# A change to a kernel

A Trainium2 kernel in Tile for eight cores. Each change is traced through the code before it is run; then its result is given, and at the end why.

## The reference

~~~python
import numpy as np
import jax
import jax.numpy as jnp
def _softmax(x, axis=-1):
    return jax.nn.softmax(x, axis=axis)
def _gelu(x):
    return jax.nn.gelu(x, approximate=True)
def _silu(x):
    return jax.nn.silu(x)
def _sigmoid(x):
    return jax.nn.sigmoid(x)
def _layernorm(x, axis=-1, eps=1e-05):
    m = jnp.mean(x, axis=axis, keepdims=True)
    v = jnp.var(x, axis=axis, keepdims=True)
    return (x - m) / jnp.sqrt(v + eps)
def _scatter_add(tgt, idx, src, axis=0):
    return tgt.at[idx].add(src)
def _segment_sum(src, seg, n):
    return jax.ops.segment_sum(src, seg, n)
kernel_name = 'mk_adj_ffn_d1_adj_r2_20ecc3'
def setup_float32(seed: int=0):
    np.random.seed(seed)
    _w = jnp.asarray
    def _rec_inputs():
        import jax
        import jax.numpy as jnp
        _gk = jax.random.key(0)
        x = -0.0005207 + 1.001 * jax.random.normal(jax.random.fold_in(_gk, 1), (128, 128, 128), jnp.float32)
        _w = (1.0 + jnp.arange(128, dtype=jnp.float32)) ** (-0.5)
        _w = _w / _w.mean()
        _pij = jnp.clip(0.03125 * _w[:, None] * _w[None, :], 0.0, 1.0)
        _a = jax.random.uniform(jax.random.fold_in(_gk, 2), (128, 128, 128)) < _pij
        _a = jnp.logical_or(_a, jnp.swapaxes(_a, -1, -2))
        _a = jnp.logical_or(_a, jnp.eye(128, dtype=bool))
        _af = _a.astype(jnp.float32)
        _af = _af * jax.random.uniform(jax.random.fold_in(_gk, 3), (128, 128, 128), jnp.float32, 0.05, 1)
        adj = _af
        return (x, adj)
    x, adj = _rec_inputs()
    def _L0_gnn_setup():
        import jax, jax.numpy as jnp
        import numpy as np
        EPS = 1e-07
        key = jax.random.key(0)
        k1, k2, k3, k4, k5 = jax.random.split(key, 5)
        B, L, D, U = (8, 512, 128, 128)
        seq_data = jax.random.normal(k1, (B, L, D), dtype=jnp.float32)
        graph = jax.random.uniform(k2, (B, L, L), dtype=jnp.float32)
        scale = 1.0 / np.sqrt(D)
        e_weight = jax.random.normal(k3, (D, U), dtype=jnp.float32) * scale
        Wx = jax.random.normal(k4, (U, U), dtype=jnp.float32) * scale
        Wh = jax.random.normal(k5, (U, U), dtype=jnp.float32) * scale
        b = jnp.zeros((U,), dtype=jnp.float32)
        return {'seq_data': seq_data, 'graph': graph, 'e_weight': e_weight, 'Wx': Wx, 'Wh': Wh, 'b': b}
    _L0_gnn_all = _L0_gnn_setup()
    _L0_gnn_in = {k: v for k, v in _L0_gnn_all.items() if k in ('e_weight', 'Wx', 'Wh', 'b')}
    del _L0_gnn_all
    def _L0_ffn_setup():
        import jax, jax.numpy as jnp
        import numpy as np
        B, S, H, F, E, K = (8, 2048, 128, 256, 16, 2)
        EPS = 1e-05
        key = jax.random.key(0)
        ks = jax.random.split(key, 9)
        sc = 0.02
        return {'x': jax.random.normal(ks[0], (B, S, H), dtype=jnp.float32), 'gate_w': jax.random.normal(ks[1], (H, E), dtype=jnp.float32) * sc, 'gate_b': jnp.zeros((E,), dtype=jnp.float32), 'w1': jax.random.normal(ks[2], (E, H, F), dtype=jnp.float32) * sc, 'b1': jnp.zeros((E, F), dtype=jnp.float32), 'w2': jax.random.normal(ks[3], (E, F, H), dtype=jnp.float32) * sc, 'b2': jnp.zeros((E, H), dtype=jnp.float32), 'gamma': jnp.ones((H,), dtype=jnp.float32), 'beta': jnp.zeros((H,), dtype=jnp.float32)}
    _L0_ffn_all = _L0_ffn_setup()
    _L0_ffn_in = {k: v for k, v in _L0_ffn_all.items() if k in ('gate_w', 'gate_b', 'w1', 'b1', 'w2', 'b2', 'gamma', 'beta')}
    del _L0_ffn_all
    return {'x': x, 'adj': adj, 'L0_gnn_e_weight': _L0_gnn_in['e_weight'], 'L0_gnn_Wx': _L0_gnn_in['Wx'], 'L0_gnn_Wh': _L0_gnn_in['Wh'], 'L0_gnn_b': _L0_gnn_in['b'], 'L0_ffn_gate_w': _L0_ffn_in['gate_w'], 'L0_ffn_gate_b': _L0_ffn_in['gate_b'], 'L0_ffn_w1': _L0_ffn_in['w1'], 'L0_ffn_b1': _L0_ffn_in['b1'], 'L0_ffn_w2': _L0_ffn_in['w2'], 'L0_ffn_b2': _L0_ffn_in['b2'], 'L0_ffn_gamma': _L0_ffn_in['gamma'], 'L0_ffn_beta': _L0_ffn_in['beta']}
def reference_float32(x, adj, L0_gnn_e_weight, L0_gnn_Wx, L0_gnn_Wh, L0_gnn_b, L0_ffn_gate_w, L0_ffn_gate_b, L0_ffn_w1, L0_ffn_b1, L0_ffn_w2, L0_ffn_b2, L0_ffn_gamma, L0_ffn_beta):
    import jax
    import jax.numpy as jnp
    def _L0_gnn_ref(seq_data, graph, e_weight, Wx, Wh, b):
        import jax, jax.numpy as jnp
        import numpy as np
        EPS = 1e-07
        beta = jnp.einsum('bld,du->blu', seq_data, e_weight)
        norm = jnp.maximum(jnp.sum(graph, axis=2), EPS)
        beta = beta / norm[:, :, None]
        agg = jnp.einsum('blu,blm->bmu', beta, graph)
        B, L, U = agg.shape
        h0 = jnp.zeros((B, U), dtype=agg.dtype)
        def step(h, x):
            h = jnp.tanh(x @ Wx + h @ Wh + b)
            return (h, h)
        _, ys = jax.lax.scan(step, h0, jnp.swapaxes(agg, 0, 1))
        return jnp.swapaxes(ys, 0, 1)
    def _L0_ffn_ref(x, gate_w, gate_b, w1, b1, w2, b2, gamma, beta):
        import jax, jax.numpy as jnp
        import numpy as np
        B, S, H, F, E, K = (8, 2048, 128, 256, 16, 2)
        EPS = 1e-05
        gate_logits = x @ gate_w + gate_b
        topk_vals, topk_idx = jax.lax.top_k(gate_logits, K)
        topk_w = jax.nn.softmax(topk_vals, axis=-1)
        h = jax.nn.relu(jnp.einsum('bsh,ehf->bsef', x, w1) + b1)
        expert_out = jnp.einsum('bsef,efh->bseh', h, w2) + b2
        sel = jnp.take_along_axis(expert_out, topk_idx[:, :, :, None], axis=2)
        moe = jnp.sum(topk_w[..., None] * sel, axis=2)
        y = x + moe
        mu = jnp.mean(y, axis=-1, keepdims=True)
        var = jnp.var(y, axis=-1, keepdims=True)
        return (y - mu) / jnp.sqrt(var + EPS) * gamma + beta
    x = x + _L0_gnn_ref(_layernorm(x, axis=-1), adj, L0_gnn_e_weight, L0_gnn_Wx, L0_gnn_Wh, L0_gnn_b)
    x = x + _L0_ffn_ref(_layernorm(x, axis=-1), L0_ffn_gate_w, L0_ffn_gate_b, L0_ffn_w1, L0_ffn_b1, L0_ffn_w2, L0_ffn_b2, L0_ffn_gamma, L0_ffn_beta)
    return x
_drawn_inputs = setup_float32
def setup_float32(seed=0):
    import zlib
    import numpy as np
    out = dict(_drawn_inputs(seed))
    spreads = {'L0_gnn_b': (0.0, 0.1),
     'L0_ffn_gate_b': (0.0, 0.1),
     'L0_ffn_b1': (0.0, 0.8),
     'L0_ffn_b2': (0.0, 0.267),
     'L0_ffn_gamma': (1.0, 0.2),
     'L0_ffn_beta': (0.0, 0.1)}
    factors = {'L0_ffn_w1': 3.836, 'L0_ffn_w2': 3.031}
    for name, (base, spread) in spreads.items():
        noise = np.random.default_rng([zlib.crc32(name.encode()), seed]).standard_normal(out[name].shape)
        drawn = base * np.exp(spread * noise) if base else spread * noise
        out[name] = jnp.asarray(drawn.astype(out[name].dtype))
    for name, factor in factors.items():
        out[name] = (out[name] * factor).astype(out[name].dtype)
    return out
def setup_inputs():
    return {k: jnp.asarray(v).astype(jnp.bfloat16) for k, v in setup_float32(0).items()}
def reference(**inputs):
    out = reference_float32(**{k: v.astype(jnp.float32) for k, v in inputs.items()})
    return jax.tree.map(lambda v: v.astype(jnp.bfloat16), out)
~~~

## The kernel

This version passes the check below.

~~~python
import contextlib
from concourse import mybir, masks
import concourse.bass as bass
BF = mybir.dt.bfloat16
F32 = mybir.dt.float32
ALU = mybir.AluOpType
ACTF = mybir.ActivationFunctionType
ENG = mybir.EngineType
NB = 16
L = 128
D = 128
NE = 16
S = 8
NCH = L // S
SP_ = 32
NA = 10
NXP = 5
NSEM = 16
def input_shard_spec():
    cores = ("core_a", "core_b", "hbm")
    return {"x": (cores, None, None), "adj": (cores, None, None)}
def kernel(tc, ins, outs):
    nc = tc.nc
    x, adj = ins["x"], ins["adj"]
    out = outs[0]
    st = contextlib.ExitStack()
    with st:
        st.enter_context(tc.manual_schedule())
        cst = st.enter_context(tc.tile_pool(name="cst", bufs=1))
        wk = st.enter_context(tc.tile_pool(name="wk", bufs=3))
        big = st.enter_context(tc.tile_pool(name="big", bufs=3))
        hp = st.enter_context(tc.tile_pool(name="hp", bufs=5))
        dr = st.enter_context(tc.tile_pool(name="dr", bufs=3, space=bass.MemoryType.DRAM))
        ppx = st.enter_context(tc.tile_pool(name="ppx", bufs=2, space=bass.MemoryType.PSUM))
        ppz = st.enter_context(tc.tile_pool(name="ppz", bufs=3, space=bass.MemoryType.PSUM))
        ppo = st.enter_context(tc.tile_pool(name="ppo", bufs=2, space=bass.MemoryType.PSUM))
        ppt = st.enter_context(tc.tile_pool(name="ppt", bufs=1, space=bass.MemoryType.PSUM))
        x_l = cst.tile([128, NB, D], BF, name="x_l")
        g_l = cst.tile([128, NB, L], BF, name="g_l")
        ew = cst.tile([128, 128], BF, name="ew")
        wx = cst.tile([128, 128], BF, name="wx")
        wh = cst.tile([128, 128], BF, name="wh")
        bvec = cst.tile([128, 1], BF, name="bvec")
        gw = cst.tile([128, NE], BF, name="gw")
        b2 = cst.tile([128, D], BF, name="b2")
        gam = cst.tile([128, D], BF, name="gam")
        bet = cst.tile([128, D], BF, name="bet")
        gbt = cst.tile([128, NE], BF, name="gbt")
        w1 = cst.tile([128, NE, 256], BF, name="w1")
        w1a = cst.tile([128, NE, 256], BF, name="w1a")
        x_t = cst.tile([128, NCH, D], BF, name="x_t")
        w2 = cst.tile([128, NE, 2, D], BF, name="w2")
        def ld_x(c):
            def f():
                nc.sync.dma_start(out=x_t[:, c, :], in_=x[:, c * S:(c + 1) * S, :].rearrange("b t d -> b (t d)"))
            return f
        for q in range(4):
            bs = slice(q * 4, q * 4 + 4)
            nc.sync.dma_start(out=x_l[:, bs, :], in_=x[bs].rearrange("b l d -> l b d"))
            nc.sync.dma_start(out=g_l[:, bs, :], in_=adj[bs].rearrange("b l d -> l b d"))
        nc.scalar.dma_start(out=ew[:], in_=ins["L0_gnn_e_weight"][:, :])
        nc.scalar.dma_start(out=wx[:], in_=ins["L0_gnn_Wx"][:, :])
        warm = cst.tile([128, 1], F32, name="warm")
        nc.vector.memset(warm[:], 0.0)
        nc.scalar.activation(warm[:], warm[:], ACTF.Tanh)
        nc.sync.dma_start(out=wh[:], in_=ins["L0_gnn_Wh"][:, :])
        nc.sync.dma_start(out=bvec[:], in_=ins["L0_gnn_b"][:].rearrange("(p o) -> p o", o=1))
        nc.sync.dma_start(out=w1[:], in_=ins["L0_ffn_w1"].rearrange("e h f -> h e f"))
        nc.sync.dma_start(out=gw[:], in_=ins["L0_ffn_gate_w"][:, :])
        for c in range(4):
            ld_x(c)()
        nc.sync.dma_start(out=w1a[127:128, :, :], in_=ins["L0_ffn_b1"].rearrange("(o e) f -> o e f", o=1))
        nc.sync.dma_start(out=gbt[:], in_=ins["L0_ffn_gate_b"][:].partition_broadcast(128))
        nc.sync.dma_start(out=bet[:], in_=ins["L0_ffn_beta"][:].partition_broadcast(128))
        nc.sync.dma_start(out=w2[:], in_=ins["L0_ffn_w2"].rearrange("e (a p) h -> p e a h", p=128))
        nc.vector.memset(b2[:], 0.0)
        nc.sync.dma_start(out=b2[0:NE, :], in_=ins["L0_ffn_b2"][:, :])
        nc.sync.dma_start(out=gam[:], in_=ins["L0_ffn_gamma"][:].partition_broadcast(128))
        for c in range(4, NCH):
            ld_x(c)()
        idf = cst.tile([128, 128], F32, name="idf")
        masks.make_identity(nc, idf[:])
        half = cst.tile([128, 4], F32, name="half")
        nc.gpsimd.memset(half[:], 0.5)
        nhalf = cst.tile([128, 1], F32, name="nhalf")
        nc.gpsimd.memset(nhalf[:], -0.5)
        h0 = cst.tile([128, NB], BF, name="h0")
        nc.vector.memset(h0[:], 0.0)
        ones = cst.tile([128, 512], BF, name="ones")
        nc.vector.memset(ones[:], 1.0)
        Gp = [cst.tile([128, 128], BF, name=f"Gp{i}") for i in range(2)]
        xa = [cst.tile([128, 128], BF, name=f"xa{i}") for i in range(2)]
        for i in range(2):
            nc.vector.memset(Gp[i][:], 0.0)
            nc.vector.memset(xa[i][:], 1.0)
        cmat = cst.tile([128, 128], BF, name="cmat")
        nc.vector.tensor_scalar(cmat[:], idf[:], 1.0 / 128, None, ALU.subtract)
        idb = cst.tile([128, 128], BF, name="idb")
        nc.vector.tensor_copy(idb[:], idf[:])
        amat = cst.tile([128, 128], BF, name="amat")
        nc.gpsimd.affine_select(out=amat[:], in_=idb[:], compare_op=ALU.is_ge, fill=-1.0, base=126,
                                pattern=[[0, 128]], channel_multiplier=-1)
        rmat = cst.tile([128, 128], BF, name="rmat")
        nc.vector.tensor_copy(rmat[:], idb[:])
        nc.vector.memset(rmat[:, 127:128], -1.0)
        nc.gpsimd.affine_select(out=rmat[:], in_=rmat[:], compare_op=ALU.is_ge, fill=0.0, base=126,
                                pattern=[[0, 128]], channel_multiplier=-1)
        bdiag = cst.tile([128, 128], BF, name="bdiag")
        igh = cst.tile([128, 128 + NE], BF, name="igh")
        nc.vector.tensor_copy(igh[:, 0:128], idf[:])
        gl = cst.tile([128, NE], BF, name="gl")
        W = cst.tile([128, 128], BF, name="W")
        xT = cst.tile([128, NCH, 128], BF, name="xT")
        P_sb = cst.tile([128, L, NB], BF, name="P_sb")
        def rsq(o, v):
            nc.gpsimd.tensor_scalar(o, v, 1e-5, None, ALU.add)
            nc.gpsimd.tensor_tensor(o, o, nhalf[:], ALU.pow)
        pst = {}
        def fuse_w():
            p_e = ppt.tile([128, 128], F32, name="pt", tag="pt")
            nc.tensor.matmul(p_e[:], lhsT=ew[:], rhs=cmat[:], start=True, stop=True)
            ewT = cst.tile([128, 128], BF, name="ewT")
            nc.scalar.copy(ewT[:], p_e[:])
            p_w = ppt.tile([128, 128], F32, name="pt", tag="pt")
            nc.tensor.matmul(p_w[:], lhsT=ewT[:], rhs=wx[:], start=True, stop=True)
            nc.scalar.copy(W[:], p_w[:])
        def prep_stats(q):
            mv = wk.tile([128, 4, 2], F32, name="mv", bufs=4)
            sums = wk.tile([128, 4], F32, name="sums", bufs=4)
            rs = wk.tile([128, 4], F32, name="rs", bufs=4)
            pst[q] = mv, sums, rs
            stt = wk.tile([128, 4, 6], F32, name="stt", bufs=4)
            for j in range(4):
                nc.vector.bn_stats(stt[:, j, :], x_l[:, q * 4 + j, :])
            for j in range(4):
                nc.vector.bn_aggr(mv[:, j, :], stt[:, j, :])
            nc.gpsimd.tensor_scalar(rs[:], mv[:, :, 1], 1e-5, None, ALU.add)
            nc.gpsimd.tensor_tensor(rs[:], rs[:], half[:], ALU.pow)
            for j in range(4):
                junk = wk.tile([128, L], BF, name="junk")
                nc.scalar.activation(junk[:], g_l[:, q * 4 + j, :], ACTF.Copy, accum_out=sums[:, j:j + 1])
        def prep_agg(q):
            bs = slice(q * 4, q * 4 + 4)
            mv, sums, rs = pst[q]
            ri = wk.tile([128, 4], F32, name="ri", bufs=4)
            nc.vector.scalar_tensor_tensor(ri[:], sums[:], 1e-7, rs[:], ALU.max, ALU.mult)
            rr = wk.tile([128, 4], F32, name="rr", bufs=4)
            nc.vector.reciprocal(rr[:], ri[:])
            pz = ppz.tile([128, 4, 128], F32, name="pz", tag="pz")
            xs = wk.tile([128, 4, D], BF, name="xs", bufs=4)
            nc.vector.tensor_tensor(xs[:], x_l[:, bs, :], rr[:].unsqueeze(2).to_broadcast([128, 4, D]), ALU.mult)
            for j in range(4):
                nc.tensor.matmul(pz[:, j, :], lhsT=xs[:, j, :], rhs=g_l[:, q * 4 + j, :], start=True, stop=True)
            if q < 3:
                nc.scalar.copy(P_sb[:, :, bs], pz[:].rearrange("p b m -> p m b"))
            else:
                nc.scalar.copy(P_sb[:, 0:SP_, bs], pz[:, :, 0:SP_].rearrange("p b m -> p m b"))
                nc.vector.tensor_copy(P_sb[:, SP_:, bs], pz[:, :, SP_:].rearrange("p b m -> p m b"))
        yT = {}
        psx = {}
        def scan_bias(k):
            def f():
                p = ppx.tile([128, SP_, NB], F32, name="px", tag="px")
                psx[k] = p
                nc.tensor.matmul(p[:], lhsT=bdiag[:], rhs=ones[:], start=True, stop=False, skip_group_check=True)
            return f
        def scan_pre(k, lo=0, hi=SP_):
            def f():
                nc.tensor.matmul(psx[k][:, lo:hi, :], lhsT=W[:], rhs=P_sb[:, k * SP_ + lo:k * SP_ + hi, :],
                                 start=False, stop=False, skip_group_check=True)
            return f
        prep_stats(0)
        prep_stats(1)
        fuse_w()
        prep_agg(0)
        prep_stats(2)
        prep_agg(1)
        prep_stats(3)
        nc.vector.tensor_scalar(bdiag[:], idf[:], bvec[:, 0:1], None, ALU.mult)
        scan_bias(0)()
        prep_agg(2)
        prep_agg(3)
        units = []
        def add(key, fn):
            units.append((key, len(units), fn))
        def aug_gate():
            p = ppt.tile([128, NE], F32, name="pt", tag="pt")
            nc.tensor.matmul(p[:], lhsT=cmat[:], rhs=gw[:], start=True, stop=True)
            nc.vector.tensor_copy(igh[:, 128:], p[:])
            nc.vector.tensor_tensor(gl[:], p[:], igh[:, 128:], ALU.subtract)
        augp = {}
        def aug_w1(e):
            def f():
                augp[e] = ppz.tile([128, 256], F32, name="pz", tag="pz")
                nc.tensor.matmul(augp[e][:], lhsT=amat[:], rhs=w1[:, e, :], start=True, stop=True)
            return f
        def aug_w1b(e):
            def f():
                nc.scalar.copy(w1a[0:127, e, :], augp[e][0:127, :])
            return f
        def tr_x(i):
            def f():
                p = ppz.tile([128, 4, 128], BF, name="pz", tag="pz")
                for j in range(4):
                    nc.tensor.transpose(p[:, j, :], x_t[:, 4 * i + j, :], idb[:])
                nc.vector.tensor_copy(xT[:, 4 * i:4 * i + 4, :], p[:])
            return f
        def scan_step(t):
            def f():
                c, tl = divmod(t, S)
                if tl == 0:
                    yT[c] = big.tile([128, NB, S], BF, name="yT", bufs=5)
                if t == 0:
                    hprev = h0[:]
                else:
                    pc, ptl = divmod(t - 1, S)
                    hprev = yT[pc][:, :, ptl]
                ps = psx[t // SP_][:, t % SP_, :]
                nc.tensor.matmul(ps, lhsT=wh[:], rhs=hprev, start=False, stop=True, skip_group_check=True)
            return f
        def scan_act(t):
            def f():
                c, tl = divmod(t, S)
                nc.scalar.activation(yT[c][:, :, tl], psx[t // SP_][:, t % SP_, :], ACTF.Tanh)
            return f
        TF = 5.0
        G8 = TF / 8
        ev = [dr.tile([8, 128, D], BF, name=f"ev{c}", bufs=1) for c in range(NCH)]
        osb = [cst.tile([128, D], BF, name=f"osb{c}") for c in range(NCH)]
        env = {c: {} for c in range(NCH)}
        cc = st.enter_context(tc.collective(replica_groups=[list(range(8))],
                                            shared_outs=[e[:] for e in ev], sems=NSEM))
        def stage_a(c, ab):
            e_ = env[c]
            def a0():
                p = ppt.tile([128, 128 + NE], F32, name="pt", tag="pt")
                yf = yT[c][:].rearrange("p b t -> p (b t)")
                pg = p[:, 128:]
                nc.tensor.matmul(p[:], lhsT=yf, rhs=igh[:], start=True, stop=False, skip_group_check=True)
                nc.tensor.matmul(pg, lhsT=yf, rhs=gl[:], start=False, stop=False, skip_group_check=True)
                nc.tensor.matmul(pg, lhsT=xT[:, c, :], rhs=igh[:, 128:], start=False, stop=False, skip_group_check=True)
                nc.tensor.matmul(pg, lhsT=xT[:, c, :], rhs=gl[:], start=False, stop=True, skip_group_check=True)
                e_["p"] = p
            def a1():
                x1 = e_["x1"] = wk.tile([128, D], F32, name="x1", bufs=3)
                nc.vector.tensor_tensor(x1[:], e_["p"][:, 0:128], x_t[:, c, :], ALU.add)
            def a1b():
                pg = e_["pg"] = wk.tile([128, NE], F32, name="pg")
                nc.scalar.copy(pg[:], e_["p"][:, 128:])
            def a2():
                stt = e_["st"] = wk.tile([128, 6], F32, name="st1")
                nc.vector.bn_stats(stt[:], e_["x1"][:])
            def a3():
                mv = e_["mv"] = wk.tile([128, 2], F32, name="mv1")
                nc.vector.bn_aggr(mv[:], e_["st"][:])
            def a4():
                r = e_["r"] = wk.tile([128, 1], F32, name="r1")
                rsq(r[:], e_["mv"][:, 1:2])
            def a4b():
                e_["x1b"] = wk.tile([128, D], F32, name="x1b", bufs=6)
                nc.gpsimd.tensor_tensor(e_["x1b"][:], e_["x1"][:], bet[:], ALU.add)
            def a5():
                lg = e_["lg"] = wk.tile([128, NE], F32, name="lg")
                nc.vector.scalar_tensor_tensor(lg[:], e_["pg"][:], e_["r"][:, 0:1], gbt[:], ALU.mult, ALU.add)
            def a6():
                mx = e_["mx"] = wk.tile([128, 8], F32, name="mx")
                nc.vector.max(mx[:], e_["lg"][:])
            def a7():
                nc.vector.tensor_scalar(xa[c % 2][:, 0:127], e_["x1"][:, 0:127], e_["mv"][:, 0:1], e_["r"][:, 0:1],
                                        ALU.subtract, ALU.mult)
            def a8():
                ctr = e_["ctr"] = wk.tile([128, 1], F32, name="ctr")
                mx = e_["mx"]
                nc.vector.tensor_scalar(ctr[:], mx[:, 0:1], mx[:, 1:2], -0.5, ALU.add, ALU.mult)
            def a9():
                msk = e_["msk"] = wk.tile([128, NE], F32, name="msk")
                nc.vector.tensor_scalar(msk[:], e_["lg"][:], e_["mx"][:, 1:2], 0.5, ALU.is_ge, ALU.mult)
            def a10():
                th = e_["th"] = wk.tile([128, NE], F32, name="th")
                nc.scalar.activation(th[:], e_["lg"][:], ACTF.Tanh, bias=e_["ctr"][:, 0:1])
            def a11():
                nc.vector.scalar_tensor_tensor(Gp[c % 2][:, 0:NE], e_["th"][:], 1.0, e_["msk"][:], ALU.add, ALU.mult)
            def a12():
                p2 = ppt.tile([128, 128], BF, name="pt", tag="pt")
                nc.tensor.transpose(p2[:], xa[c % 2][:], idb[:])
                e_["p2"] = p2
            def a13():
                e_["xaT"] = big.tile([128, 128], BF, name="xaT", bufs=5)
                nc.scalar.copy(e_["xaT"][:], e_["p2"][:])
            def a14():
                p = ppt.tile([128, 128], BF, name="pt", tag="pt")
                nc.tensor.transpose(p[:], Gp[c % 2][:], idb[:])
                e_["p3"] = p
            def a15():
                e_["GT"] = big.tile([128, 128], BF, name="GT", bufs=5)
                nc.vector.tensor_copy(e_["GT"][:], e_["p3"][:])
            def a16():
                wbc = e_["wbc"] = big.tile([128, NE, 128], BF, name="wbc", bufs=3)
                scr = dr.tile([NE, 128], BF, name="scr")
                nc.sync.dma_start(out=scr[:], in_=e_["GT"][0:NE, :])
                nc.sync.dma_start(out=wbc[:].rearrange("p e t -> p (e t)"),
                                  in_=scr[:].rearrange("e t -> (e t)").partition_broadcast(128))
            fast = ((0.05, a0), (0.4, a1), (0.38, a1b), (0.65, a2), (0.95, a3), (1.15, a4), (1.9, a4b), (2.1, a5),
                    (2.35, a6), (2.4, a7), (2.7, a8), (2.75, a9), (2.95, a10), (2.9, a12), (3.2, a13), (3.4, a11),
                    (3.6, a14), (3.8, a15), (4.1, a16))
            slots = ((0.7, a0), (2.0, a1), (1.15, a1b), (2.35, a2), (2.87, a3), (3.1, a4), (8.1, a4b), (4.4, a5),
                     (4.75, a6), (4.9, a7), (5.32, a8), (5.5, a9), (6.05, a10), (5.6, a12), (6.4, a13), (7.15, a11),
                     (7.6, a14), (8.05, a15), (8.4, a16))
            for (d, f), (ds, _) in zip(fast, slots):
                add(ab + d if c < 3 else ab + G8 * (ds - 0.3), f)
        def XS(c, i):
            def f():
                if i == 0:
                    env[c]["xs"] = big.tile([128, NA, 128], BF, name="xse", bufs=3)
                en, a, b = ((nc.gpsimd, 0, 2), (nc.gpsimd, 2, NXP), (nc.vector, NXP, NA))[i]
                en.tensor_tensor(env[c]["xs"][:, a:b, :], env[c]["wbc"][:, a:b, :],
                                 env[c]["xaT"][:].unsqueeze(1).to_broadcast([128, b - a, 128]), ALU.mult)
            return f
        ga = []
        for i in range(0, NA, 2):
            ga.append(("A", [(i, 0), (i, 1), (i + 1, 0), (i + 1, 1)]))
        d0 = NA
        gd = [("D", [(d0 + k, 0) for k in range(4)]), ("D", [(d0 + k, 1) for k in range(4)]),
              ("D", [(d0 + 4, 0), (d0 + 5, 0), (d0 + 4, 1), (d0 + 5, 1)])]
        groups = [gd[0], ga[0], gd[1], ga[1], ga[2], gd[2], ga[3], ga[4]]
        def Z(c, g, k):
            def f():
                kind, blk = groups[g]
                e_ = env[c]
                if k == 0:
                    e_["pz", g] = ppz.tile([128, 4, 128], F32, name="pz", tag="pz")
                    e_["h", g] = hp.tile([128, 4, 128], BF, name="h")
                pz, h = e_["pz", g], e_["h", g]
                lo, hi = 2 * k, 2 * k + 2
                for j in range(lo, hi):
                    e, f_ = blk[j]
                    rhs = e_["xaT"][:] if kind == "D" else e_["xs"][:, e, :]
                    nc.tensor.matmul(pz[:, j, :], lhsT=w1a[:, e, f_ * 128:(f_ + 1) * 128], rhs=rhs,
                                     start=True, stop=True)
            return f
        def RELU(c, g, k):
            def f():
                kind, blk = groups[g]
                e_ = env[c]
                pz, h = e_["pz", g], e_["h", g]
                e0 = blk[0][0]
                if kind == "A":
                    nc.scalar.activation(h[:, 2 * k:2 * k + 2, :], pz[:, 2 * k:2 * k + 2, :], ACTF.Relu)
                elif blk[0][1] != blk[3][1]:
                    nc.vector.scalar_tensor_tensor(h[:, 2 * k:2 * k + 2, :], pz[:, 2 * k:2 * k + 2, :], 0.0,
                                                   e_["wbc"][:, e0:e0 + 2, :], ALU.max, ALU.mult)
                elif k == 0:
                    nc.vector.scalar_tensor_tensor(h[:], pz[:], 0.0, e_["wbc"][:, e0:e0 + 4, :], ALU.max, ALU.mult)
            return f
        def M2(c, g, k):
            def f():
                kind, blk = groups[g]
                e_ = env[c]
                if g == 0 and k == 0:
                    e_["po"] = ppo.tile([128, D], F32, name="po")
                po = e_["po"][:]
                if g == 0 and k == 0:
                    nc.tensor.matmul(po, lhsT=e_["GT"][:], rhs=b2[:], start=True, stop=False, skip_group_check=True)
                    nc.tensor.matmul(po, lhsT=e_["xaT"][:], rhs=rmat[:], start=False, stop=False,
                                     skip_group_check=True)
                h = e_["h", g]
                for j in (2 * k, 2 * k + 1):
                    e, f_ = blk[j]
                    nc.tensor.matmul(po, lhsT=h[:, j, :], rhs=w2[:, e, f_, :],
                                     start=False, stop=(g == 7 and j == 3), skip_group_check=True)
            return f
        def stage_o(c, lb):
            e_ = env[c]
            def l0():
                y2 = e_["y2"] = wk.tile([128, D], F32, name="y2")
                nc.scalar.copy(y2[:], e_["po"][:])
            def l1():
                stt = e_["st2"] = wk.tile([128, 6], F32, name="st2")
                nc.vector.bn_stats(stt[:], e_["y2"][:])
            def l2():
                mv = e_["mv2"] = wk.tile([128, 2], F32, name="mv2")
                nc.vector.bn_aggr(mv[:], e_["st2"][:])
            def l3():
                r = e_["r2"] = wk.tile([128, 1], F32, name="r2")
                rsq(r[:], e_["mv2"][:, 1:2])
            def l4():
                o1 = e_["o1"] = wk.tile([128, D], F32, name="o1")
                nc.vector.scalar_tensor_tensor(o1[:], e_["y2"][:], e_["mv2"][:, 0:1], gam[:],
                                               ALU.subtract, ALU.mult)
            def l5():
                nc.vector.scalar_tensor_tensor(osb[c][:], e_["o1"][:], e_["r2"][:, 0:1], e_["x1b"][:],
                                               ALU.mult, ALU.add)
            for d, f in ((11.3, l0), (12.0, l1), (12.62, l2), (13.7, l4), (13.3, l3), (15.3, l5), (16.4, SEND(c)),
                         (24.5, STORE(c))):
                add(lb + G8 * d, f)
        pend = {}
        def SEND(c):
            def f():
                k = c * NSEM // NCH
                pend[k] = pend.get(k, 0) + cc.remote_dma_broadcast_einops(
                    ev[c][:], osb[c][:], remote_sem=cc.sems[k], repeat="R p f -> S R p f")
                if c == NCH - 1 or (c + 1) * NSEM // NCH != k:
                    cc.wait_inc(cc.sems[k], pend[k], acquire=[ev[d][:] for d in range(NCH) if d * NSEM // NCH == k])
            return f
        def STORE(c):
            def f():
                nc.sync.dma_start(out=out[:, c * S:(c + 1) * S, :].rearrange("n t d -> n (t d)"),
                                  in_=ev[c][:].rearrange("r (b t) d -> (r b) (t d)", t=S))
            return f
        T0 = 0.455
        f0 = S * T0 + 9.8
        n0 = int(f0 / T0)
        def slot(x):
            return f0 + G8 * x
        def ts(n):
            if n <= n0:
                return n * T0
            return slot((n - n0) * 21.47 / 24 if n < n0 + 24 else n - n0 - 2.53)
        add(-0.5, scan_pre(0, 0, 8))
        add(-0.1, scan_pre(0, 8, SP_))
        add(-0.05, aug_gate)
        for i in range(4):
            add(-0.06 + i * 4.5, tr_x(i))
        for i in range(16):
            add(ts(i) + 0.05, aug_w1((i + 10) % 16))
            add(ts(i) + 0.32, aug_w1b((i + 10) % 16))
        for k in range(1, L // SP_):
            add(ts(k * SP_) - 6, scan_bias(k))
            add(ts(k * SP_) - 5, scan_pre(k))
        for t in range(L):
            add(ts(t), scan_step(t))
            add(ts(t) + (0.2 if t <= n0 else 0.41 * G8), scan_act(t))
        for c in range(NCH):
            fb = f0 + c * TF
            ab = ts((c + 1) * S) + 0.35 * c if c < 3 else ts(c * S + 7) + 0.83 * G8
            stage_a(c, ab)
            for i in range(2):
                add(fb - G8 * (1.2 - i if c < 3 else 3.55 - 2.15 * i), XS(c, i))
            add(fb - 0.25 * G8, XS(c, 2))
            for g in range(8):
                for k in range(2):
                    add(fb + G8 * (g + 1.02 + 0.42 * k), RELU(c, g, k))
                    add(fb + G8 * (g + k / 2), Z(c, g, k))
                    add(fb + G8 * (g + 3.25 + k / 2), M2(c, g, k))
            stage_o(c, fb)
        units.sort(key=lambda u: (u[0], u[1]))
        for _, _, fn in units:
            fn()
~~~

## The check

Each version is built for the chip and then run in the instruction-level simulator with its race detector on. The run must end, and the outputs must be finite and agree with the reference within bounds. A version can fail by a data race, a semaphore race, a deadlock, NaN or inf, wrong values, a read of memory that it has not written, or a refusal by the build. The simulator fills memory that was never written with NaN and refuses most reads of bytes that still belong to an earlier tile. Tile gives a tile its slot at its first write; tiles of one tag take their slots in the order in which the code first writes them, while other ready work may be reordered; a deadlock over slots is found when the kernel is built. The race detector takes semaphore waits and drains, with what follows from them, as order. Queue order serves between TensorE's matmuls and transposes, except in the row-tile case below; on another engine it does not order a compute instruction's write after an earlier compute instruction's read, whatever the distance. It also counts as data races, when nothing orders them, two engines on one PSUM bank and 32-partition quadrant, reads included; two matmuls from different row tiles of one tiling mode into one bank and quadrant; and two Pool instructions in which different Q7 cores both read or both write the same 16 partitions, the cores being counted from each operand's start partition. A wait on an engine's compute instruction covers its earlier compute instructions. Most reads of SBUF or PSUM bytes last written under another tensor's name are refused, padding included.

## Change 1, to the kernel above

~~~diff
--- before.py
+++ after.py
@@ -76,7 +76,7 @@
         nc.vector.memset(b2[:], 0.0)
         nc.sync.dma_start(out=b2[0:NE, :], in_=ins["L0_ffn_b2"][:, :])
         nc.sync.dma_start(out=gam[:], in_=ins["L0_ffn_gamma"][:].partition_broadcast(128))
-        for c in range(4, NCH):
+        for c in range(4, 8):
             ld_x(c)()
         idf = cst.tile([128, 128], F32, name="idf")
         masks.make_identity(nc, idf[:])
@@ -300,10 +300,10 @@
                 nc.sync.dma_start(out=scr[:], in_=e_["GT"][0:NE, :])
                 nc.sync.dma_start(out=wbc[:].rearrange("p e t -> p (e t)"),
                                   in_=scr[:].rearrange("e t -> (e t)").partition_broadcast(128))
-            fast = ((0.05, a0), (0.4, a1), (0.38, a1b), (0.65, a2), (0.95, a3), (1.15, a4), (1.9, a4b), (2.1, a5),
+            fast = ((0.05, a0), (0.4, a1), (0.64, a1b), (0.65, a2), (0.95, a3), (1.15, a4), (1.9, a4b), (2.1, a5),
                     (2.35, a6), (2.4, a7), (2.7, a8), (2.75, a9), (2.95, a10), (2.9, a12), (3.2, a13), (3.4, a11),
                     (3.6, a14), (3.8, a15), (4.1, a16))
-            slots = ((0.7, a0), (2.0, a1), (1.15, a1b), (2.35, a2), (2.87, a3), (3.1, a4), (8.1, a4b), (4.4, a5),
+            slots = ((0.7, a0), (2.0, a1), (3.05, a1b), (2.35, a2), (2.87, a3), (3.1, a4), (8.1, a4b), (4.4, a5),
                      (4.75, a6), (4.9, a7), (5.32, a8), (5.5, a9), (6.05, a10), (5.6, a12), (6.4, a13), (7.15, a11),
                      (7.6, a14), (8.05, a15), (8.4, a16))
             for (d, f), (ds, _) in zip(fast, slots):
@@ -420,7 +420,9 @@
         add(-0.1, scan_pre(0, 8, SP_))
         add(-0.05, aug_gate)
         for i in range(4):
-            add(-0.06 + i * 4.5, tr_x(i))
+            add(-0.06 if i == 0 else 8.4 + 1.82 * (i - 1) + 9 * (i // 2), tr_x(i))
+        for c in range(8, NCH):
+            add(11 + 0.6 * (c - 8), ld_x(c))
         for i in range(16):
             add(ts(i) + 0.05, aug_w1((i + 10) % 16))
             add(ts(i) + 0.32, aug_w1b((i + 10) % 16))
~~~

### Trace

1. The diff, in order.
 - Preamble loop: `range(4, NCH)` becomes `range(4, 8)`, so the early `ld_x` loads fill `x_t[:, 0:8, :]` only.
 - `fast`: `a1b` goes 0.38 to 0.64. It is an ACT read of the `pt` bank and the first write of `pg`.
 - `slots`: `a1b` goes 1.15 to 3.05.
 - `tr_x(i)` keys become -0.06, 8.4, 19.22, 21.04. These touch tag `pz` and `xT`.
 - New units `ld_x(8..15)` at 11 + 0.6(c-8), on the sync queue, writing `x_t[:, c, :]`.

2. Constants: T0 = 0.455, f0 = 3.64 + 9.8 = 13.44, n0 = 29, G8 = 0.625. So ts(8) = 3.64, ts(16) = 7.28, ts(24) = 10.92, ts(31) = 14.56, ts(39) = 19.03, ts(71) = 38.1.

3. Does any read of `x_t` precede its load in code order? `tr_x(0)` and `tr_x(1)` read chunks 0..7, loaded in the preamble. `ld_x(8)` is at 11 and `ld_x(11)` at 12.8; `tr_x(2)` reads 8..11 at 19.22. `ld_x(15)` is at 15.2; `tr_x(3)` reads 12..15 at 21.04. `a1(8)` also reads `x_t[:, 8, :]`, but only past 38. Every load is emitted first, so each read becomes a tracked read-after-write with a DMA wait. `add(..., ld_x(c))` passes the returned `f`, with `c` bound per call.

4. Does `a0` read `xT` before its transpose? `a0(0)` is at 3.69, after `tr_x(0)`. `a0(4)` is at 19.03 + 0.52 + 0.25 = 19.80 and needs `tr_x(1)`, at 8.4. `a0(8)` is near 38.9 and needs `tr_x(2)`, at 19.22. `a0(12)` is later still; `tr_x(3)` is at 21.04. All producers come first.

5. Can the sync queue block in a cycle? `a16(1)` is at 7.63 + 4.1 = 11.73, so `ld_x(10..15)` sit behind it and `ld_x(15)` precedes `a16(2)` at 15.72. `a16(1)` waits on `GT` from `a15(1)`, whose chain uses `x_t[:, 1, :]`. Nothing there needs chunks 8..15. The first `STORE`, at 28.75, is behind all loads. No back edge arises.

6. Do the moved `tr_x` units starve `pz`, with three slots? At 8.4 the `aug_w1` tiles (last `aug_w1b` at 7.15) are done and Z begins at 13.44. At 19.22, chunk 1 stands at slot 1.25: g=1 is live, g=0 had its single D RELU at 1.02. At 21.04 it stands at 4.16: g=3 (kind A, second RELU at 4.44) and g=4 are live, and `tr_x(3)` takes the third slot. Its DVE copy is in the same unit. Z(1,5,0) at 5.0 comes after g=3's last RELU is emitted. Each slot's earlier accessors come first in code, so waiting ends.

7. Does stale `has_written` state matter in those slots? Transposes overwrite, and each Z matmul uses `start=True`, a single complete product per column block. The Trainium skill's PSUM page says clearing bits leaves data in place, so the four blocks do not disturb one another.

8. Is `a1b` still before its consumer and before `pt` is reused? Fast: `a1b` 0.64, `a5` 2.1, `a12` 2.9. Slots: 3.05, 4.4, 5.6. So `e_["pg"]` exists when read, and the one `pt` slot is released by `a1` and `a1b` before `a12`'s tile in code. For chunk 4, `a0` at 19.80 precedes `a15(3)` at 15.08 + 0.625·7.75 = 19.92. That slot wait needs `a14(3)`, at 19.64, ahead on PE, and a DVE copy which depends on nothing from `a0(4)`; neither endpoint is moved by the diff. It resolves.

9. Could `a1` (DVE) and `a1b` (ACT) collide on one bank? Both read the same `pt` tile, whose 576 bytes lie in one bank; the Trainium skill's PSUM page counts read against read as a collision. They are accesses by two engines to one bank of one tensor, which Tile serializes; the order is now DVE then ACT. ACT waiting for `a1(c)` cannot cycle: `a1(c)` needs only PE, the `x_t` load and an `x1` slot. The `x1` reader `a4b(c-3)` lies well earlier in code.

10. Tag `pg` has three buffers and `a5` follows within its chunk, so reuse is ordered. No shape or operand changes, and no new memory is taken.

11. The riskiest new access is `tr_x(2)` reading late-loaded chunks; its loads at 11 to 12.8 against 19.22 close it. The swapped bank reads rest on same-tensor bank serialization. No failing line was found, so the forecast is a pass.

Verdict before the run: it passes the check (chance of passing: 92 in 100).

### Result

The version passed the check.

## Why change 1 passed

A near version produced NaN or inf:

~~~text
concourse.bass_interp.WorkerFailure: Worker process crashed during simulation: 1 (exit code 1), 2 (exit code 1), 3 (exit code 1), 4 (exit code 1), 5 (exit code 1), 6 (exit code 1), 7 (exit code 1), 8 (exit code 1)
Worker 1 raised bass_rust.NonfiniteError: pz_809 has 65536 nan elements, 100%
(The other workers' errors are in this exception's `raised`, and on stderr.)
~~~

From that version to this one:

~~~diff
--- before.py
+++ after.py
@@ -423,5 +423,5 @@
             add(-0.06 if i == 0 else 8.4 + 1.82 * (i - 1) + 9 * (i // 2), tr_x(i))
         for c in range(8, NCH):
-            add(ts(c * S // 2 + 8), ld_x(c))
+            add(11 + 0.6 * (c - 8), ld_x(c))
         for i in range(16):
             add(ts(i) + 0.05, aug_w1((i + 10) % 16))
~~~

The change could most easily have broken at `tr_x(2)`, which transposes `x_t[:, 8:12, :]`. Those chunks left the early loop when `range(4, NCH)` became `range(4, 8)`.

The line that keeps it right is `add(11 + 0.6 * (c - 8), ld_x(c))`. It gives chunks 8 to 11 the keys 11 to 12.8 and chunk 15 the key 15.2. `tr_x(2)` has key 19.22 and `tr_x(3)` has 21.04. Units are sorted by key, so each load is written in the code before its reader, and Tile adds the wait.

The near version keyed the loads with `ts(c * S // 2 + 8)`. That puts chunk 8 at ts(40), about 19.59, and chunk 11 at ts(52), about 26.30, all after 19.22. Chunks 12 to 15, from 28.73 on, follow 21.04. With the reader written first, no earlier write exists to wait for, and the transposes take unwritten `x_t` bytes, which the simulator fills with NaN.

The message fits: a `pz` tile of 128 by 4 by 128 holds 65536 elements, all NaN. It is likely the tile of `tr_x(2)`, the first such reader; the message does not name the instruction. The deciding rule is that Tile takes dependencies in the order in which the code writes the accesses; the NaN fill is the check's rule.

On a chip. No chip run of this version is shown, and a pass in the simulator leaves that open.

The trace in hindsight. The forecast was right. Step 3 decided it: it compared the load keys 11 to 12.8 and 15.2 with the reader keys 19.22 and 21.04. The recount confirms n0 = 29, the sync order in step 5, slots 1.25 and 4.16 in step 6, the 576 bytes in step 9, and 19.80 against 19.92 in step 8. The result settles the doubts over the `pz` and `pt` slots and over the swapped order of `a1` and `a1b` on one bank.

To carry over. When loads move from a preamble into a key-sorted schedule, compute the key of every load and of its earliest reader: a load written after its reader gives that reader nothing to wait for.
